# A change to a kernel

A Trainium2 kernel in raw Bass. Each change is traced through the code before it is run; then its result is given, and at the end why.

## The inputs

From the reference program:

~~~python
kernel_name = 'mk_flamingo_gated_d4_seqx_r4_b9c0dd'
~~~

The reference program's inputs, by name, type and shape:

~~~text
x: float32 [4, 1024, 256]
ctx_768: float32 [4, 77, 192]
mask_BxS2_bk0: bool [4, 77]
g_xattn: float32 [4]
g_ffn: float32 [4]
L0_xattn_ln_x_g: float32 [192]
L0_xattn_ln_x_b: float32 [192]
L0_xattn_ln_l_g: float32 [256]
L0_xattn_ln_l_b: float32 [256]
L0_xattn_qn_g: float32 [64]
L0_xattn_kn_g: float32 [64]
L0_xattn_Wq: float32 [256, 256]
L0_xattn_Wkv: float32 [512, 192]
L0_xattn_Wlkv: float32 [512, 256]
L0_xattn_Wo: float32 [256, 256]
L0_xattn_bo: float32 [256]
L0_ffn_router_w: float32 [256, 8]
L0_ffn_router_b: float32 [8]
L0_ffn_expert_w: float32 [8, 256, 256]
L0_ffn_expert_b: float32 [8, 256]
L1_xattn_Wq: float32 [256, 256]
L1_xattn_bq: float32 [256]
L1_xattn_Wk: float32 [192, 256]
L1_xattn_bk: float32 [256]
L1_xattn_Wv: float32 [192, 256]
L1_xattn_bv: float32 [256]
L1_xattn_Wo: float32 [256, 256]
L1_xattn_bo: float32 [256]
L1_ffn_gate_w: float32 [256, 8]
L1_ffn_w1: float32 [8, 256, 128]
L1_ffn_w2: float32 [8, 128, 256]
L1_ffn_w3: float32 [8, 256, 128]
L2_xattn_Wq: float32 [256, 1024]
L2_xattn_Wkv: float32 [192, 2048]
L2_xattn_Wproj: float32 [1024, 256]
L2_xattn_bproj: float32 [256]
L2_ffn_kernel: float32 [256, 256]
L2_ffn_bias: float32 [256]
L2_ffn_a: float32 [256, 16]
L2_ffn_b: float32 [16, 256]
L3_xattn_Wq: float32 [256, 256]
L3_xattn_bq: float32 [256]
L3_xattn_Wk: float32 [192, 256]
L3_xattn_bk: float32 [256]
L3_xattn_Wv: float32 [192, 256]
L3_xattn_bv: float32 [256]
L3_xattn_W1: float32 [256, 512]
L3_xattn_b1: float32 [512]
L3_xattn_W2: float32 [512, 256]
L3_xattn_b2: float32 [256]
L3_ffn_router_w: float32 [8, 256]
L3_ffn_w1: float32 [8, 256, 1024]
L3_ffn_b1: float32 [8, 1024]
L3_ffn_w2: float32 [8, 1024, 256]
L3_ffn_b2: float32 [8, 256]
~~~

## The kernel

This version passes the check below. Parts that the changes do not touch are left out, as marked.

~~~python
from contextlib import ExitStack, contextmanager
import concourse.bass as bass
from concourse import mybir
F32 = mybir.dt.float32
BF16 = mybir.dt.bfloat16
U8 = mybir.dt.uint8
U32 = mybir.dt.uint32
ALU = mybir.AluOpType
ACT = mybir.ActivationFunctionType
AX = mybir.AxisListType
P = 128
B, S, D = 4, 1024, 256
T = S // P
DK = D // P
BLK = 512
NB = S // BLK
TB = BLK // P
M = 77
# ... lines 19 to 21 left out
H0, DH0 = 4, 64
H1, DH1 = 16, 16
H2, DH2 = 16, 64
G = DK
HG = H1 // G
# ... lines 27 to 36 left out
COLS, at = {}, 0
# ... lines 38 to 44 left out
def flamingo_kernel(nc, a, out, upto=8):
    ctx = ExitStack()
    with ctx:
        named = []
        def sb(name, shape, dt=F32, stack=ctx):
            named.append(name)
            name = name if stack is ctx else f"{name}_{len(named)}"
            return stack.enter_context(nc.sbuf_tensor(name, shape, dt))
# ... lines 53 to 55 left out
        def bank(i, n=512):
            return psum[:, 512 * i:512 * i + n]
# ... lines 58 to 64 left out
        def stage(name, count):
# ... lines 66 to 70 left out
                def _(sp):
                    sp.sem_clear(range(old[0].num, old[-1].num + 1))
# ... lines 73 to 76 left out
        ident = sb("ident", [P, P])
# ... lines 78 to 82 left out
        tg = sb("tg", [P, 8])
        neg_half = sb("neg_half", [P, 16])
        rank = sb("rank", [P, T, E])
# ... lines 86 to 92 stand in the diff
        prob = sb("prob", [P, B * T])
        taken = sb("taken", [P, E])
        x = sb("x", [P, T, D])
        xn = sb("xn", [P, T, D])
        xT = sb("xT", [P, DK, S])
# ... lines 98 to 107 left out
        w0_o = wsb("w0_o", [P, DK, D])
# ... lines 109 to 118 left out
        w2_q = wsb("w2_q", [P, DK, H2 * DH2])
        w2_kv = wsb("w2_kv", [P, 2, 2 * H2 * DH2])
        w2_o = wsb("w2_o", [P, H2 * DH2 // P, D])
# ... lines 122 to 138 left out
        def loaded(eng, group):
            eng.wait_ge(*loads[group])
# ... lines 141 to 145 left out
        with stage("prepare", 9) as (block, (zeroed, selected, tanhed, maxed, absmax, scaled,
# ... lines 147 to 179 left out
            def _(pool):
# ... lines 181 to 198 left out
                def choose(ap, op, value, base, pattern, mult):
                    pool.affine_select(out=ap, in_=ap, compare_op=op, fill=value, base=base, pattern=pattern,
                                       channel_multiplier=mult).then_inc(selected, 1)
                choose(ident[:, :], ALU.not_equal, 1.0, 0, [[-1, P]], 1)
                choose(upper[:, :], ALU.is_ge, 0.0, 0, [[1, P]], -1)
                choose(head_of_feature[:, :], ALU.is_ge, 0.0, 0, [[-DH1, HG]], 1)
# ... lines 205 to 211 stand in the diff
                pool.wait_ge(maxed, 1)
                pool.partition_all_reduce(kscale[:, 1:2], kscale[:, 0:1], P,
                                          bass.bass_isa.ReduceOp.max).then_inc(absmax, 1)
            @block.scalar
            def _(act):
                loaded(act, "cols")
                act.activation(tg[:, :], cols[:, COLS["gates"]:COLS["gates"] + 8], ACT.Tanh).then_inc(tanhed, 1)
            @block.vector
            def _(dve):
                dve.memset(zeros[:, :, :], 0.0).then_inc(cleared, 1)
# ... lines 222 to 244 left out
        def tiles_of(c):
            return range(c * TB, (c + 1) * TB)
        def tok(t):
            return slice(t * P, (t + 1) * P)
        def blk(c):
            return slice(c * BLK, (c + 1) * BLK)
# ... lines 251 to 285 left out
                def _(pe):
                    for c in range(NB):
                        for t in tiles_of(c):
                            pe.wait_ge(normed, T * (rounds - 1) + t + 1)
                            for k in range(DK):
                                pe.transpose(bank(DK * c + k)[:, tok(t % TB)], xn[:, t, tok(k)],
                                             ident[:, :]).then_inc(turned, 1)
# ... lines 293 to 302 left out
        def project_stage(name, o_tok, w, group, chunks, gate, c0=0, count=T):
            with stage(name, 4) as (block, (turned, evac, summed, updated)), ExitStack() as tmp:
                oT = sb("oT", [P, 2, chunks, P], stack=tmp)
# ... lines 306 to 327 left out
                def _(act):
                    for t in range(count):
                        act.wait_ge(turned, chunks * (t + 1))
                        if t >= 2:
                            act.wait_ge(summed, t - 1)
                        for i in range(per):
                            n = min(4, chunks - 4 * i)
                            act.activation(oT[:, t % 2, 4 * i:4 * i + n, :],
                                           bank(per * (t % 2) + i, n * P).rearrange("p (k q) -> p k q", q=P),
                                           ACT.Copy).then_inc(evac, 1)
                @block.vector
                def _(dve):
                    for t in range(count):
# ... lines 341 to 346 stand in the diff
                c_tok = sb("c_tok", [M, C], stack=tmp)
                c_nrm = sb("c_nrm", [M, C], stack=tmp)
# ... lines 349 to 384 left out
                def _(pool):
                    pool.wait_ge(stated, 2)
                    pool.tensor_scalar(rs[:, 0:1], mv[:, 1:2], EPS, None, ALU.add).then_inc(added, 1)
                    pool.wait_ge(added, 1)
                    pool.tensor_tensor(rs[:, 1:2], rs[:, 0:1], neg_half[0:M, 0:1], ALU.pow).then_inc(powed, 1)
                @block.tensor
                def _(pe):
                    pe.wait_ge(cs, 16)
                    pe.transpose(bank(0, M), c_tok[:, 0:P], ident[0:M, 0:M])
                    pe.transpose(bank(1, M)[0:C1, :], c_tok[:, P:C], ident[0:M, 0:M]).then_inc(turned, 1)
                    pe.wait_ge(normed, 1)
                    pe.transpose(bank(2, M), c_nrm[:, 0:P], ident[0:M, 0:M])
                    pe.transpose(bank(3, M)[0:C1, :], c_nrm[:, P:C], ident[0:M, 0:M]).then_inc(turned, 1)
                @block.scalar
                def _(act):
                    act.wait_ge(turned, 1)
                    act.activation(ctxT[:, 0, :], bank(0, M), ACT.Copy).then_inc(evac, 1)
                    act.activation(ctxT[0:C1, 1, :], bank(1, M)[0:C1, :], ACT.Copy).then_inc(evac, 1)
                    act.wait_ge(turned, 2)
                    act.activation(cnT[:, 0, :], bank(2, M), ACT.Identity, bias=col("ln_x_b", 0),
                                   scale=col("ln_x_g", 0)).then_inc(evac, 1)
                    act.activation(cnT[0:C1, 1, :], bank(3, M)[0:C1, :], ACT.Identity,
                                   bias=col("ln_x_b", 1)[0:C1, :], scale=col("ln_x_g", 1)[0:C1, :]).then_inc(evac, 1)
        NK0 = T + 1
        KEYS0 = S + M
        def key_rows(j):
            return P if j < T else M
# ... lines 412 to 422 stand in the diff
                @block.tensor
                def _(pe):
                    loaded(pe, "w0")
                    def turn_tile(j):
# ... lines 427 to 434 left out
                        mm.then_inc(turned, 1)
# ... lines 436 to 464 left out
                def _(act):
                    def evacuate(j):
# ... lines 467 to 469 left out
                        if j < T:
                            act.activation(qT[:, :, tok(j)], both[:, 0:DK, :], ACT.Identity,
                                           scale=col("qn_g"), bias=0.0)
                        for i in range(2):
                            r = slice(DH0 * i, DH0 * (i + 1))
                            op = act.activation(kT[r, i::2, j * P:j * P + n], both[r, DK:2 * DK, :], ACT.Identity,
                                                scale=col("kn_g")[r, :], bias=0.0)
                        op.then_inc(evac, 1)
                    for j in range(NK0):
                        n = key_rows(j)
                        lo = 0 if j < T else D
                        act.wait_ge(qk_done, j + 1)
                        if j >= 2:
# ... lines 483 to 490 stand in the diff
                    evacuate(NK0 - 2)
                    evacuate(NK0 - 1)
                @block.vector
                def _(dve):
                    def scale_tile(j):
# ... lines 496 to 498 left out
                        if j >= 2:
                            dve.wait_ge(turned, j - 1)
                        dve.tensor_tensor(qk[0:n, j % 2, h * DH0:].rearrange("p (h d) -> p h d", d=DH0),
                                          qk_bank(j)[0:n, h * DH0:].rearrange("p (h d) -> p h d", d=DH0),
                                          ri[0:n, j, h:].unsqueeze(2).to_broadcast([n, 2 * H0 - h, DH0]),
                                          ALU.mult).then_inc(normed, 1)
                    def bf_tile(j):
                        n = key_rows(j)
                        dve.wait_ge(evac, j + 1)
                        if j < T:
                            dve.tensor_copy(qTb[:, :, tok(j)], qT[:, :, tok(j)])
# ... lines 510 to 516 stand in the diff
                        dve.wait_ge(squared, j + 1)
                        dve.tensor_reduce(ss[0:n, j, h:], sq[0:n, j % 2, h * DH0:].rearrange("p (h d) -> p h d", d=DH0),
                                          AX.X, ALU.add).then_inc(summed, 1)
# ... lines 520 to 527 left out
                def _(pool):
                    for i in range(2):
                        pool.memset(kT[DH0 * (1 - i):DH0 * (2 - i), i::2, :], 0.0).then_inc(cleared, 1)
                    pool.wait_ge(cleared, 2)
                    for j in range(NK0):
                        n = key_rows(j)
                        h = 0 if j < T else H0
                        pool.wait_ge(summed, j + 1)
                        pool.tensor_scalar(fl[0:n, j, h:], ss[0:n, j, h:], 1.0 / DH0, 1e-16, ALU.mult,
                                           ALU.max).then_inc(floored, 1)
# ... lines 538 to 551 stand in the diff
                    return divmod(u, NB)
                def ring(u, j):
                    return bank(3 + (u * R + j + 1) % 3)
                @block.tensor
                def _(pe):
                    def score_max(u, q):
# ... lines 558 to 560 left out
                        if u * TB + q:
                            pe.wait_ge(maxed, u * TB + q)
# ... lines 563 to 578 left out
                    def turn_max(u):
                        pe.wait_ge(maxed, TB * (u + 1))
                        bank_free(u, -1)
                        for q in range(TB):
                            mm = pe.transpose(ring(u, -1)[0:1, tok(q)], mx[:, u % 2, q:q + 1], ident[:, :])
                        mm.then_inc(turned, 1)
                    def scores(u, j):
                        h, c = unit(u)
                        w = key_rows(j)
                        if j == 0:
                            pe.wait_ge(shifted, u + 1)
# ... lines 590 to 592 left out
                        pe.matmul(ring(u, j)[0:w, :], ones_bf[0:1, 0:w], shift[:, u % 2, :],
                                  start=False, stop=True).then_inc(sdone, 1)
                    def values(u, j):
                        h = unit(u)[0]
                        n = u * NK0 + j
                        w = key_rows(j)
# ... lines 599 to 609 stand in the diff
                    for n in range(UNITS * NK0 + 2):
                        u, j = divmod(n, NK0)
                        if u < UNITS:
                            scores(u, j)
# ... lines 614 to 620 left out
                def _(act):
                    for n in range(UNITS * NK0):
                        u, j = divmod(n, NK0)
                        w = key_rows(j)
# ... lines 625 to 631 stand in the diff
                def _(dve):
                    def find_shift(u):
                        for q in range(TB):
                            dve.wait_ge(scored, u * TB + q + 1)
                            dve.tensor_reduce(mx[:, u % 2, q:q + 1], psum[:, 0:KEYS0], AX.X,
                                              ALU.max).then_inc(maxed, 1)
                        dve.wait_ge(turned, u + 1)
                        dve.tensor_scalar(shift[:, u % 2, :], ring(u, -1)[0:1, :], -1.0, None,
                                          ALU.mult).then_inc(shifted, 1)
# ... lines 641 to 651 stand in the diff
                        if u + 1 < UNITS:
                            find_shift(u + 1)
                        outputs(u)
# ... lines 655 to 672 left out
        def moe0_stage():
            with stage("moe0", 10) as (block, (logged, centred, exped, step, weighted, turned, wt_ready,
# ... lines 675 to 722 left out
                def _(dve):
                    chain = chained(dve, step)
                    total, inverse, best, order, gate = (s1[:, i, :] for i in range(5))
# ... lines 726 to 847 left out
                    def update(t):
                        dve.wait_ge(down, PAIRS * (t + 1))
                        dve.scalar_tensor_tensor(out=x[:, t, :], in0=bank(5 + t % 2, D), scalar=tg[:, 5:6],
                                                 in1=x[:, t, :], op0=ALU.mult, op1=ALU.add).then_inc(updated, 1)
# ... lines 852 to 894 left out
                def _(act):
                    for i in range(G * NB):
                        g, c = divmod(i, NB)
                        act.wait_ge(q_done, i + 1)
                        act.activation(qT[:, g, blk(c)], bank(i % 2), ACT.Identity,
                                       bias=col(bq, g)).then_inc(q_evac, 1)
# ... lines 901 to 922 left out
                def _(pool):
                    for g in range(G):
                        pool.tensor_copy(vbig[:, :, g, DH1::DH1 + 1], head_of_row[:, :, :])
                    for i in range(G * NB):
                        g, c = divmod(i, NB)
                        pool.wait_ge(q_evac, i + 1)
                        pool.tensor_copy(qTb[:, g, blk(c)], qT[:, g, blk(c)])
        def small_shift_stage(name, qTb, kbdb, shift, clip):
            with stage(name, 5) as (block, (scored, maxed, capped, turned, shifted)), ExitStack() as tmp:
                mx = sb("mx", [P, T, H1], stack=tmp)
# ... lines 933 to 966 left out
                def _(act):
                    for c in range(NB):
                        act.wait_ge(turned, c + 1)
                        act.activation(shift[:, blk(c)], bank(6 + c)[0:H1, :], ACT.Copy,
                                       scale=-1.0).then_inc(shifted, 1)
# ... lines 972 to 974 left out
                pt = sb("pt", [P, NPT, BLK], stack=tmp)
                rc = sb("rc", [P, 2, TB, HG], stack=tmp)
# ... lines 977 to 1036 left out
        def clipped_attend_stage(name, qT, kbd, vbig, shift, o_tok):
            with stage(name, 7) as (block, (sdone, clipped, shifted, edone, pv, recd, ok)), ExitStack() as tmp:
                NPT = 4
                sc = sb("sc", [P, NPT, BLK], stack=tmp)
                pt = sb("pt", [P, NPT, BLK], stack=tmp)
                rc = sb("rc", [P, 2, TB, HG], stack=tmp)
# ... lines 1043 to 1049 left out
                def _(pe):
                    def scores(n):
# ... lines 1052 to 1059 left out
                    def values(n):
# ... lines 1061 to 1066 left out
                        for q in range(TB):
                            mm = pe.matmul(bank(4 + 2 * (u % 2) + q // 2)[:, VW * (q % 2):VW * (q % 2 + 1)],
                                           pt[0:w, n % NPT, tok(q)], vbig[0:w, ch, g, :],
                                           start=(ch == 0 and q % 2 == 0), stop=(ch == len(CH) - 1),
                                           skip_group_check=True)
# ... lines 1072 to 1078 left out
                def _(act):
                    for n in range(NB * N):
# ... lines 1081 to 1085 left out
                        act.activation(pt[0:w, n % NPT, :], sc[0:w, n % NPT, :], ACT.Exp,
                                       scale=float(DH1) ** -0.5).then_inc(edone, 1)
                @block.vector
                def _(dve):
# ... lines 1090 to 1109 left out
                    for n in range(total):
                        w = CH[where(n)[2]][1]
                        dve.wait_ge(sdone, n + 1)
                        if n >= NPT:
                            dve.wait_ge(edone, n - NPT + 1)
# ... lines 1115 to 1118 left out
                        if n >= len(CH) + 3 and (n - 3) % len(CH) == 0:
                            normalise((n - 3) // len(CH) - 1)
                    subtract(total - 1)
# ... lines 1122 to 1128 stand in the diff
                    for j in range(KC2):
                        for kc, r in enumerate((P, C1)):
                            mm = pe.matmul(bank(j // 4)[:, (j % 4) * M:(j % 4 + 1) * M], w2_kv[0:r, kc, tok(j)],
                                           ctxT[0:r, kc, :], start=(kc == 0), stop=(kc == 1))
                    mm.then_inc(k_done, 1)
                    for i in range(2):
                        for kc, r in enumerate((P, C1)):
                            mm = pe.matmul(bank(2 + i)[0:M, :], ctxT[0:r, kc, :],
                                           w2_kv[0:r, kc, H2 * DH2 + 512 * i:H2 * DH2 + 512 * (i + 1)],
                                           start=(kc == 0), stop=(kc == 1))
                        mm.then_inc(v_done, 1)
                @block.scalar
# ... lines 1141 to 1251 stand in the diff
                @block.tensor
                def _(pe):
                    loaded(pe, "lora")
                    for c in range(NB):
# ... lines 1256 to 1259 left out
                    for t in range(T):
                        if t >= 4:
                            pe.wait_ge(updated, t - 3)
# ... lines 1263 to 1268 left out
                def _(act):
                    for c in range(NB):
                        act.wait_ge(a_done, c + 1)
                        act.activation(lowT[:, c, :], bank(c)[0:16, :], ACT.Copy).then_inc(a_evac, 1)
                @block.vector
                def _(dve):
                    for t in range(T):
                        dve.wait_ge(summed, t + 1)
                        dve.scalar_tensor_tensor(out=x[:, t, :], in0=bank(2 + t % 4, D), scalar=tg[:, 6:7],
                                                 in1=x[:, t, :], op0=ALU.mult, op1=ALU.add).then_inc(updated, 1)
        def mlp3_stage(o_tok):
            with stage("mlp3", 6) as (block, (turned, evac, h_done, h_evac, summed, updated)), ExitStack() as tmp:
                oT = sb("oT", [P, DK, S], stack=tmp)
# ... lines 1282 to 1324 left out
                def _(dve):
                    for t in range(T):
                        dve.wait_ge(summed, t + 1)
                        dve.scalar_tensor_tensor(out=x[:, t, :], in0=bank(6 + t % 2, D), scalar=tg[:, 3:4],
                                                 in1=x[:, t, :], op0=ALU.mult, op1=ALU.add).then_inc(updated, 1)
# ... lines 1330 to 1335 left out
                before = sb("before", [P, T + 1, E], stack=tmp)
# ... lines 1337 to 1340 left out
                def _(sp):
                    sp.dma_start(residual.rearrange("(b t p) d -> b p t d", p=P, t=T)[bass.ds(b, 1)]
                                 .rearrange("o p t d -> p (o t) d"), x[:, :, :]).then_inc(saved, 16)
                    sp.wait_ge(saved, 16)
# ... lines 1345 to 1357 left out
                def _(act):
                    act.wait_ge(centred, 1)
                    act.activation(ex[:, :, :], lg[:, :, :], ACT.Exp).then_inc(exped, 1)
# ... lines 1361 to 1398 left out
                def _(pool):
                    pool.wait_ge(placed, 1)
                    for t in range(T):
                        pool.indirect_dma_start(out=slots_in, out_offset=bass.IndirectOffsetOnAxis(
                            ap=to[:, t:t + 1], axis=0), in_=xn[:, t, :], in_offset=None,
                            bounds_check=SLOTS - 1, oob_is_err=False).then_inc(sent, 16)
                    pool.wait_ge(sent, b * (16 * T) + 16 * T)
# ... lines 1406 to 1453 left out
                def _(act):
                    for n in range(2 * FC):
                        half, f = divmod(n, FC)
                        act.wait_ge(up_done, n + 1)
                        act.activation(hT[:, f, half * HALF:(half + 1) * HALF], bank(4 + n % 2, HALF), ACT.Gelu,
                                       bias=b1[:, f:f + 1]).then_inc(gelued, 1)
# ... lines 1460 to 1468 left out
        def expert_loads(sp, e, buf, loading):
            w1, w2, b1, b2, tk = buf
# ... lines 1471 to 1503 left out
                def _(pool):
                    pool.wait_ge(indexed, 1)
                    for t in range(T):
                        pool.indirect_dma_start(out=got[:, t, :], out_offset=None, in_=slots_out,
                                                in_offset=bass.IndirectOffsetOnAxis(ap=idx[:, t:t + 1], axis=0),
                                                bounds_check=SLOTS - 1, oob_is_err=True).then_inc(fetched[t], 16)
# ... lines 1510 to 1513 left out
        with nc.Fori(0, B) as b:
# ... lines 1515 to 1517 left out
            with ExitStack() as tmp:
                qT = sb("qT0", [P, DK, S], stack=tmp)
# ... lines 1520 to 1529 stand in the diff
            if upto > 2:
                norm_stage("norm2", bias_row="bo1")
                with ExitStack() as tmp:
# ... lines 1533 to 1536 left out
                project_stage("project1", xn, w1_o, "w1", DK, 1)
            if upto > 3:
                norm_stage("norm3")
                moe1_stage()
# ... lines 1541 to 1557 stand in the diff
            if upto > 6:
                norm_stage("norm6", bias_row="b2_3")
                with ExitStack() as tmp:
# ... lines 1561 to 1571 left out
                    def _(sp):
                        sp.dma_start(out.rearrange("(b t p) d -> b p t d", p=P, t=T)[bass.ds(b, 1)]
                                     .rearrange("o p t d -> p (o t) d"), x[:, :, :]).then_inc(dumped, 16)
                        sp.wait_ge(dumped, 16)
                        for group in loads:
                            loaded(sp, group)
# ... lines 1578 to 1588 left out
                    def _(sp):
                        expert_loads(sp, 0, bufs[0], loading)
                        sp.wait_ge(loading, 16 * 5)
# ... lines 1592 to 1641 left out
~~~

## The check

Each version is built for the chip and then run in the instruction-level simulator with its race detector on. The run must end, and the outputs must be finite and agree with the reference within bounds. A version can fail by a data race, a semaphore race, a deadlock, NaN or inf, wrong values, a read of memory that it has not written, or a refusal by the build. The simulator fills memory that was never written with NaN and refuses most reads of bytes that still belong to an earlier tile. The race detector takes semaphore waits and drains, with what follows from them, as order. Queue order serves between TensorE's matmuls and transposes, except in the row-tile case below; on another engine it does not order a compute instruction's write after an earlier compute instruction's read, whatever the distance. It also counts as data races, when nothing orders them, two engines on one PSUM bank and 32-partition quadrant, reads included; two matmuls from different row tiles of one tiling mode into one bank and quadrant; and two Pool instructions in which different Q7 cores both read or both write the same 16 partitions, the cores being counted from each operand's start partition. A wait on an engine's compute instruction covers its earlier compute instructions. Most reads of SBUF or PSUM bytes last written under another tensor's name are refused, padding included.

## Change 1, to the kernel above

~~~diff
--- before.py
+++ after.py
@@ -86,7 +86,7 @@
         head_of_feature = sb("head_of_feature", [P, HG])
         head_of_row = sb("head_of_row", [P, len(CH), HG])
         pick_row = sb("pick_row", [H1, G, GM], BF16)
-        pick2 = sb("pick2", [H2, H2, M], BF16)
+        pick2 = sb("pick2", [2, 2, M], BF16)
         mask_col = sb("mask_col", [M, 1])
         mask_row = sb("mask_row", [1, M], BF16)
         slot = sb("slot", [P, B * T], U32)
@@ -205,7 +205,7 @@
                 choose(head_of_row[:, :, :], ALU.is_ge, 0.0, 0, [[P, len(CH)], [-M, HG]], 1)
                 choose(pick_row[:, :, :].rearrange("p g (h m) -> p g h m", m=M), ALU.not_equal, 1.0, 0,
                        [[-HG, G], [-1, HG], [0, M]], 1)
-                choose(pick2[:, :, :], ALU.not_equal, 1.0, 0, [[-1, H2], [0, M]], 1)
+                choose(pick2[:, :, :], ALU.not_equal, 1.0, 0, [[-1, 2], [0, M]], 1)
                 pool.wait_ge(selected, 6)
                 choose(head_of_feature[:, :], ALU.is_ge, 0.0, DH1 - 1, [[DH1, HG]], -1)
                 choose(head_of_row[:, :, :], ALU.is_ge, 0.0, M - 1, [[-P, len(CH)], [M, HG]], -1)
@@ -341,6 +341,29 @@
                         dve.wait_ge(summed, t + 1)
                         dve.scalar_tensor_tensor(out=x[:, c0 + t, :], in0=bank(6 + t % 2, D), scalar=tg[:, gate:gate + 1],
                                                  in1=x[:, c0 + t, :], op0=ALU.mult, op1=ALU.add).then_inc(updated, 1)
+        def project_T_stage(name, oT, w, group, chunks, gate):
+            with stage(name, 2) as (block, (summed, updated)):
+                @block.tensor
+                def _(pe):
+                    loaded(pe, group)
+                    for t in range(T):
+                        if t >= 4:
+                            pe.wait_ge(updated, t - 3)
+                        for k in range(chunks):
+                            mm = pe.matmul(bank(t % 4, D), oT[:, k, tok(t)], w[:, k, :],
+                                           start=(k == 0), stop=(k == chunks - 1))
+                        mm.then_inc(summed, 1)
+                @block.vector
+                def _(dve):
+                    for t in range(T):
+                        dve.wait_ge(summed, t + 1)
+                        dve.scalar_tensor_tensor(out=x[:, t, :], in0=bank(t % 4, D), scalar=tg[:, gate:gate + 1],
+                                                 in1=x[:, t, :], op0=ALU.mult, op1=ALU.add).then_inc(updated, 1)
+        def halves(h):
+            return (slice(64 * (h % 2), 64 * (h % 2) + 64), slice(64 - 64 * (h % 2), 128 - 64 * (h % 2)))
+        NPT = 4
+        def probs(n):
+            return xn[:, 2 * (n % NPT):2 * (n % NPT) + 2, :].rearrange("p t d -> p (t d)")
         def load_stage(b):
             with stage("load", 11) as (block, (xs, cs, ms, stated, added, powed, normed, masked, turned,
                                                evac, rep)), ExitStack() as tmp:
@@ -412,11 +435,12 @@
         def qkv0_stage(qT, kT, qTb, kTb, v_aug):
             with stage("qkv0", 11) as (block, (qk_done, v_done, squared, summed, floored, powed, normed, turned,
                                                evac, v_evac, cleared)), ExitStack() as tmp:
-                sq = sb("sq", [P, 2, 2 * D], stack=tmp)
+                sq = xn[:, 0:4, :].rearrange("p (i z) d -> p i (z d)", i=2)
+                qk = xn[:, 4:8, :].rearrange("p (i z) d -> p i (z d)", i=2)
                 ss = sb("ss", [P, NK0, 2 * H0], stack=tmp)
                 fl = sb("fl", [P, NK0, 2 * H0], stack=tmp)
                 ri = sb("ri", [P, NK0, 2 * H0], stack=tmp)
-                qk = sb("qk", [P, 2, 2 * D], stack=tmp)
+                v_pairs = v_aug[:, :, :, :].rearrange("p j (k i) (z d) -> p (j k) (i z) d", i=2, z=2)
                 QB = 3
                 def qk_bank(j):
                     return bank((0, 1, 6)[j % QB])
@@ -483,8 +507,8 @@
                             act.wait_ge(summed, j - 1)
                         act.activation(sq[0:n, j % 2, lo:], qk_bank(j)[0:n, lo:], ACT.Square).then_inc(squared, 1)
                         act.wait_ge(v_done, j + 1)
-                        act.activation(v_aug[0:n, j, :, 0:DH0],
-                                       bank(2 + j % 2, D)[0:n, :].rearrange("p (h d) -> p h d", d=DH0),
+                        act.activation(v_pairs[0:n, j * DK:(j + 1) * DK, 0::3, :],
+                                       bank(2 + j % 2, D)[0:n, :].rearrange("p (k i d) -> p k i d", i=2, d=DH0),
                                        ACT.Copy).then_inc(v_evac, 1)
                         if j >= 2:
                             evacuate(j - 2)
@@ -510,7 +534,7 @@
                         for i in range(2):
                             r = slice(DH0 * i, DH0 * (i + 1))
                             dve.tensor_copy(kTb[r, :, j * P:j * P + n], kT[r, i::2, j * P:j * P + n])
-                    dve.memset(v_aug[:, :, :, DH0:DH0 + 1], 1.0)
+                    dve.memset(v_pairs[:, :, 1:3, :], 1.0)
                     for j in range(NK0):
                         n = key_rows(j)
                         h = 0 if j < T else H0
@@ -538,14 +562,12 @@
                         pool.wait_ge(floored, j + 1)
                         pool.tensor_tensor(ri[0:n, j, h:], fl[0:n, j, h:], neg_half[0:n, h:2 * H0],
                                            ALU.pow).then_inc(powed, 1)
-        def attend0_stage(qT, kT, qTb, kTb, v_aug, o_tok):
+        def attend0_stage(qT, kT, qTb, kTb, v_aug, oT):
             with stage("attend0", 9) as (block, (scored, maxed, turned, shifted, sdone, edone, pv, ok,
                                                  recd)), ExitStack() as tmp:
                 mx = sb("mx", [P, 2, TB], stack=tmp)
                 shift = sb("shift", [1, 2, BLK], BF16, stack=tmp)
-                NPT = 4
-                pt = sb("pt", [P, NPT, BLK], stack=tmp)
-                rc = sb("rc", [P, 2, TB], stack=tmp)
+                rc = sb("rc", [P, BLK], stack=tmp)
                 UNITS = H0 * NB
                 R = NK0 + 1
                 def unit(u):
@@ -599,11 +621,8 @@
                         pe.wait_ge(edone, n + 1)
                         if j == 0 and u >= 2:
                             pe.wait_ge(ok, u - 1)
-                        for q in range(TB):
-                            mm = pe.matmul(bank(6 + u % 2)[:, q * (DH0 + 1):(q + 1) * (DH0 + 1)],
-                                           pt[0:w, n % NPT, tok(q)], v_aug[0:w, j, h, :],
-                                           start=(j == 0 and q == 0), stop=(j == NK0 - 1), skip_group_check=True)
-                        mm.then_inc(pv, 1)
+                        pe.matmul(bank(6 + u % 2), v_aug[0:w, j, h, :], probs(n)[0:w, :],
+                                  start=(j == 0), stop=(j == NK0 - 1)).then_inc(pv, 1)
                     for q in range(TB):
                         score_max(0, q)
                     turn_max(0)
@@ -625,7 +644,7 @@
                         act.wait_ge(sdone, n + 1)
                         if n >= NPT:
                             act.wait_ge(pv, n - NPT + 1)
-                        act.activation(pt[0:w, n % NPT, :], ring(u, j)[0:w, :], ACT.Exp,
+                        act.activation(probs(n)[0:w, :], ring(u, j)[0:w, :], ACT.Exp,
                                        scale=float(DH0) ** -0.5,
                                        bias=(mask_col[:, 0:1] if j == T else 0.0)).then_inc(edone, 1)
                 @block.vector
@@ -641,11 +660,12 @@
                     def outputs(u):
                         h, c = unit(u)
                         dve.wait_ge(pv, NK0 * (u + 1))
-                        o = bank(6 + u % 2, TB * (DH0 + 1)).rearrange("p (q d) -> p q d", d=DH0 + 1)
-                        dve.reciprocal(rc[:, u % 2, :].unsqueeze(2), o[:, :, DH0:DH0 + 1]).then_inc(recd, 1)
+                        mine, sums = halves(h)
+                        if u:
+                            dve.wait_ge(ok, u)
+                        dve.reciprocal(rc[mine, :], bank(6 + u % 2)[sums, :]).then_inc(recd, 1)
                         dve.wait_ge(recd, u + 1)
-                        dve.tensor_tensor(o_tok[:, c * TB:(c + 1) * TB, h * DH0:(h + 1) * DH0], o[:, :, 0:DH0],
-                                          rc[:, u % 2, :].unsqueeze(2).to_broadcast([P, TB, DH0]),
+                        dve.tensor_tensor(oT[mine, h // 2, blk(c)], bank(6 + u % 2)[mine, :], rc[mine, :],
                                           ALU.mult).then_inc(ok, 1)
                     find_shift(0)
                     for u in range(UNITS):
@@ -1122,7 +1142,8 @@
                     normalise(NB * G - 1)
         KC2 = H2 * DH2 // P
         def kv2_stage(kT, kTb, v_aug):
-            with stage("kv2", 4) as (block, (k_done, k_evac, v_done, v_evac)):
+            with stage("kv2", 5) as (block, (k_done, k_evac, v_done, v_evac, cleared)):
+                v_pairs = v_aug[:, :, :].rearrange("p (k i) (z d) -> p k (i z) d", i=2, z=2)
                 @block.tensor
                 def _(pe):
                     loaded(pe, "w2")
@@ -1141,111 +1162,188 @@
                 def _(act):
                     act.wait_ge(k_done, 1)
                     for i in range(2):
-                        act.activation(kT[:, 4 * i:4 * i + 4, :], bank(i, 4 * M).rearrange("p (j m) -> p j m", m=M),
-                                       ACT.Copy).then_inc(k_evac, 1)
-                @block.vector
-                def _(dve):
-                    dve.memset(v_aug[:, :, DH2:DH2 + 1], 1.0)
+                        for p in range(2):
+                            r = slice(DH2 * p, DH2 * (p + 1))
+                            act.activation(kT[r, 8 * i + p:8 * i + 8:2, :],
+                                           bank(i, 4 * M)[r, :].rearrange("p (j m) -> p j m", m=M),
+                                           ACT.Copy).then_inc(k_evac, 1)
+                @block.vector
+                def _(dve):
+                    dve.wait_ge(cleared, 3)
                     for i in range(2):
                         dve.wait_ge(v_done, i + 1)
-                        dve.tensor_copy(v_aug[:, 8 * i:8 * i + 8, 0:DH2],
-                                        bank(2 + i)[0:M, :].rearrange("p (h d) -> p h d", d=DH2)).then_inc(v_evac, 1)
+                        dve.tensor_copy(v_pairs[0:M, 4 * i:4 * i + 4, 0::3, :],
+                                        bank(2 + i)[0:M, :].rearrange("p (k i d) -> p k i d", i=2, d=DH2)
+                                        ).then_inc(v_evac, 1)
                 @block.gpsimd
                 def _(pool):
-                    pool.wait_ge(k_evac, 2)
-                    pool.tensor_copy(kTb[:, :, :], kT[:, :, :])
-        def attend2_stage(c, qT, qTb, kT, kTb, v_aug, o_tok):
-            with stage("attend2", 12) as (block, (q_done, q_evac, q_bf, scored, maxed, turned, shifted, sdone,
-                                                  edone, pv, recd, ok)), ExitStack() as tmp:
-                mx = sb("mx", [P, TB, H2], stack=tmp)
-                shift = sb("shift", [H2, BLK], BF16, stack=tmp)
-                NPT = 2
-                pt = sb("pt", [M, NPT, BLK], stack=tmp)
-                rc = sb("rc", [P, 2, TB], stack=tmp)
-                HB = 4
-                def head(h):
-                    return slice(DH2 * (h % 2), DH2 * (h % 2) + DH2), h // 2
-                def heads_of(i):
-                    return range(2 * HB * (i % 2) + i // 2, 2 * HB * (i % 2) + i // 2 + 2 * HB, 2)
+                    pool.memset(v_aug[:, :, :], 1.0).then_inc(cleared, 1)
+                    for p in range(2):
+                        pool.memset(kT[DH2 * (1 - p):DH2 * (2 - p), p::2, :], 0.0).then_inc(cleared, 1)
+                    pool.wait_ge(cleared, 3)
+                    pool.memset(xn[:, :, :], 0.0).then_inc(cleared, 1)
+                    pool.wait_ge(cleared, 4)
+                    pool.wait_ge(k_evac, 4)
+                    for p in range(2):
+                        r = slice(DH2 * p, DH2 * (p + 1))
+                        pool.tensor_copy(kTb[r, :, :], kT[r, p::2, :]).then_inc(cleared, 1)
+                    pool.wait_ge(cleared, 6)
+        def attend2_stage(kT, kTb, v_aug):
+            with stage("attend2", 14) as (block, (q_done, q_evac, q_bf, scored, maxed, turned, shifted, sdone,
+                                                  edone, pv, recd, ok, summed,
+                                                  updated)), ExitStack() as tmp:
+                qT = sb("qT2", [P, 3, BLK], stack=tmp)
+                qTb = sb("qTb2", [P, 3, BLK], BF16, stack=tmp)
+                oT = sb("oT2", [P, KC2, BLK], stack=tmp)
+                mx = sb("mx", [P, TB, 2], stack=tmp)
+                shift = sb("shift", [2, BLK], BF16, stack=tmp)
+                rc = sb("rc", [P, BLK], stack=tmp)
+                UNITS = NB * KC2
                 @block.tensor
                 def _(pe):
-                    for j in range(KC2):
-                        if j >= 2:
-                            pe.wait_ge(q_evac, j - 1)
-                        for k in range(DK):
-                            mm = pe.matmul(bank(4 + j % 2), w2_q[:, k, tok(j)], xT[:, k, blk(c)],
-                                           start=(k == 0), stop=(k == DK - 1))
+                    def queries(u):
+                        c, k = divmod(u, KC2)
+                        if u:
+                            pe.wait_ge(q_evac, u)
+                        for kc in range(DK):
+                            mm = pe.matmul(bank(0), w2_q[:, kc, tok(k)], xT[:, kc, blk(c)],
+                                           start=(kc == 0), stop=(kc == DK - 1))
                         mm.then_inc(q_done, 1)
-                    pe.wait_ge(q_bf, KC2)
-                    for t in range(TB):
-                        for i in range(H2 // HB):
-                            n = t * (H2 // HB) + i
-                            if n >= 4:
-                                pe.wait_ge(maxed, n - 3)
-                            for s, h in enumerate(heads_of(i)):
-                                r, k = head(h)
-                                mm = pe.matmul(bank(i)[:, s * M:(s + 1) * M], qTb[r, k, tok(t)],
+                    def score_max(u):
+                        k = u % KC2
+                        pe.wait_ge(q_bf, u + 1)
+                        for i in range(2):
+                            r = halves(i)[0]
+                            if u:
+                                pe.wait_ge(maxed, 2 * (u - 1) + i + 1)
+                            for t in range(TB):
+                                mm = pe.matmul(bank(1 + i)[:, t * M:(t + 1) * M], qTb[r, u % 3, tok(t)],
                                                kTb[r, k, :], start=True, stop=True, skip_group_check=True)
                             mm.then_inc(scored, 1)
-                    pe.wait_ge(maxed, TB * (H2 // HB))
-                    for t in range(TB):
-                        mm = pe.transpose(bank(0)[0:H2, tok(t)], mx[:, t, :], ident[:, :])
-                    mm.then_inc(turned, 1)
-                    pe.wait_ge(shifted, 1)
-                    pe.wait_ge(q_evac, KC2)
-                    def scores(h):
-                        r, k = head(h)
-                        if h >= 2:
-                            pe.wait_ge(edone, h - 1)
-                        pe.matmul(bank(6 + h % 2)[0:M, :], kT[r, k, :], qT[r, k, :], start=True, stop=False)
-                        pe.matmul(bank(6 + h % 2)[0:M, :], pick2[:, h, :], shift[:, :], start=False,
+                    def turn_max(u):
+                        pe.wait_ge(maxed, 2 * (u + 1))
+                        if u:
+                            pe.wait_ge(shifted, u)
+                        for t in range(TB):
+                            mm = pe.transpose(bank(3)[0:2, tok(t)], mx[:, t, :], ident[:, :])
+                        mm.then_inc(turned, 1)
+                    def scores(u, i):
+                        k = u % KC2
+                        n = 2 * u + i
+                        if i == 0:
+                            pe.wait_ge(shifted, u + 1)
+                        if n >= 2:
+                            pe.wait_ge(edone, n - 1)
+                        pe.matmul(bank(4 + i)[0:M, :], kT[:, 2 * k + i, :], qT[:, u % 3, :], start=True, stop=False)
+                        pe.matmul(bank(4 + i)[0:M, :], pick2[:, i, :], shift[:, :], start=False,
                                   stop=True).then_inc(sdone, 1)
-                    def values(h):
-                        pe.wait_ge(edone, h + 1)
-                        if h >= 2:
-                            pe.wait_ge(ok, h - 1)
-                        for q in range(TB):
-                            mm = pe.matmul(bank(4 + h % 2)[:, q * (DH2 + 1):(q + 1) * (DH2 + 1)],
-                                           pt[:, h % NPT, tok(q)], v_aug[:, h, :], start=True, stop=True)
-                        mm.then_inc(pv, 1)
-                    for h in range(H2 + 1):
-                        if h < H2:
-                            scores(h)
-                        if h:
-                            values(h - 1)
+                    def values(u, i):
+                        n = 2 * u + i
+                        pe.wait_ge(edone, n + 1)
+                        if n >= 2:
+                            pe.wait_ge(ok, n - 1)
+                        if u >= KC2 and u % KC2 == 0:
+                            pe.wait_ge(updated, TB * (u // KC2))
+                        pe.matmul(bank(6 + i), v_aug[:, 2 * (u % KC2) + i, :], probs(n), start=True,
+                                  stop=True).then_inc(pv, 1)
+                    def project(c):
+                        pe.wait_ge(ok, 2 * KC2 * (c + 1))
+                        for t in tiles_of(c):
+                            if t % TB >= 2:
+                                pe.wait_ge(updated, t - 1)
+                            for k in range(KC2):
+                                mm = pe.matmul(bank(6 + t % 2, D), oT[:, k, tok(t % TB)], w2_o[:, k, :],
+                                               start=(k == 0), stop=(k == KC2 - 1))
+                            mm.then_inc(summed, 1)
+                    loaded(pe, "w2")
+                    queries(0)
+                    queries(1)
+                    score_max(0)
+                    turn_max(0)
+                    for u in range(UNITS):
+                        scores(u, 0)
+                        if u + 1 < UNITS:
+                            score_max(u + 1)
+                        scores(u, 1)
+                        if u and u % KC2 == 0:
+                            project(u // KC2 - 1)
+                        values(u, 0)
+                        if u + 2 < UNITS:
+                            queries(u + 2)
+                        if u + 1 < UNITS:
+                            turn_max(u + 1)
+                        values(u, 1)
+                    project(NB - 1)
                 @block.scalar
                 def _(act):
-                    for j in range(KC2):
-                        act.wait_ge(q_done, j + 1)
-                        act.activation(qT[:, j, :], bank(4 + j % 2), ACT.Copy).then_inc(q_evac, 1)
-                    for h in range(H2):
-                        act.wait_ge(sdone, h + 1)
-                        if h >= NPT:
-                            act.wait_ge(pv, h - NPT + 1)
-                        act.activation(pt[:, h % NPT, :], bank(6 + h % 2)[0:M, :], ACT.Exp,
-                                       scale=float(DH2) ** -0.5).then_inc(edone, 1)
-                @block.vector
-                def _(dve):
-                    for j in range(KC2):
-                        dve.wait_ge(q_evac, j + 1)
-                        dve.tensor_copy(qTb[:, j, :], qT[:, j, :]).then_inc(q_bf, 1)
-                    for t in range(TB):
-                        for i in range(H2 // HB):
-                            dve.wait_ge(scored, t * (H2 // HB) + i + 1)
-                            hs = heads_of(i)
-                            dve.tensor_reduce(mx[:, t, hs[0]:hs[-1] + 1:2],
-                                              bank(i, HB * M).rearrange("p (h m) -> p h m", m=M),
+                    def queries(u):
+                        act.wait_ge(q_done, u + 1)
+                        if u >= 3:
+                            act.wait_ge(sdone, 2 * (u - 2))
+                            act.wait_ge(q_bf, u - 2)
+                        act.activation(qT[:, u % 3, :], bank(0), ACT.Copy).then_inc(q_evac, 1)
+                    def shift_rows(u):
+                        act.wait_ge(turned, u + 1)
+                        if u:
+                            act.wait_ge(sdone, 2 * u)
+                        act.activation(shift[:, :], bank(3)[0:2, :], ACT.Copy, scale=-1.0).then_inc(shifted, 1)
+                    queries(0)
+                    queries(1)
+                    shift_rows(0)
+                    for u in range(UNITS):
+                        for i in range(2):
+                            n = 2 * u + i
+                            act.wait_ge(sdone, n + 1)
+                            if n >= NPT:
+                                act.wait_ge(pv, n - NPT + 1)
+                            act.activation(probs(n)[0:M, :], bank(4 + i)[0:M, :], ACT.Exp,
+                                           scale=float(DH2) ** -0.5).then_inc(edone, 1)
+                        if u + 2 < UNITS:
+                            queries(u + 2)
+                        if u + 1 < UNITS:
+                            shift_rows(u + 1)
+                @block.gpsimd
+                def _(pool):
+                    for u in range(UNITS):
+                        pool.wait_ge(q_evac, u + 1)
+                        if u >= 3:
+                            pool.wait_ge(scored, 2 * (u - 2))
+                        pool.tensor_copy(qTb[:, u % 3, :], qT[:, u % 3, :]).then_inc(q_bf, 1)
+                @block.vector
+                def _(dve):
+                    def largest(u):
+                        for i in range(2):
+                            dve.wait_ge(scored, 2 * u + i + 1)
+                            if u:
+                                dve.wait_ge(turned, u)
+                            dve.tensor_reduce(mx[:, :, i], bank(1 + i, TB * M).rearrange("p (t m) -> p t m", m=M),
                                               AX.X, ALU.max).then_inc(maxed, 1)
-                    dve.wait_ge(turned, 1)
-                    dve.tensor_scalar(shift[:, :], bank(0)[0:H2, :], -1.0, None, ALU.mult).then_inc(shifted, 1)
-                    for h in range(H2):
-                        dve.wait_ge(pv, h + 1)
-                        o = bank(4 + h % 2, TB * (DH2 + 1)).rearrange("p (q d) -> p q d", d=DH2 + 1)
-                        dve.reciprocal(rc[:, h % 2, :].unsqueeze(2), o[:, :, DH2:]).then_inc(recd, 1)
-                        dve.wait_ge(recd, h + 1)
-                        dve.tensor_tensor(o_tok[:, :, h * DH2:(h + 1) * DH2], o[:, :, 0:DH2],
-                                          rc[:, h % 2, :].unsqueeze(2).to_broadcast([P, TB, DH2]),
+                    def outputs(u, i):
+                        n = 2 * u + i
+                        mine, sums = halves(i)
+                        dve.wait_ge(pv, n + 1)
+                        if i == 0 and u >= KC2 and u % KC2 == 0:
+                            dve.wait_ge(summed, TB * (u // KC2))
+                        if n >= 2:
+                            dve.wait_ge(ok, n - 1)
+                        dve.reciprocal(rc[mine, :], bank(6 + i)[sums, :]).then_inc(recd, 1)
+                        dve.wait_ge(recd, n + 1)
+                        dve.tensor_tensor(oT[mine, u % KC2, :], bank(6 + i)[mine, :], rc[mine, :],
                                           ALU.mult).then_inc(ok, 1)
+                    def update(c):
+                        for t in tiles_of(c):
+                            dve.wait_ge(summed, t + 1)
+                            dve.scalar_tensor_tensor(out=x[:, t, :], in0=bank(6 + t % 2, D), scalar=tg[:, 2:3],
+                                                     in1=x[:, t, :], op0=ALU.mult, op1=ALU.add).then_inc(updated, 1)
+                    largest(0)
+                    for u in range(UNITS):
+                        if u + 1 < UNITS:
+                            largest(u + 1)
+                        if u and u % KC2 == 0:
+                            update(u // KC2 - 1)
+                        outputs(u, 0)
+                        outputs(u, 1)
+                    update(NB - 1)
         def lora_stage():
             with stage("lora", 4) as (block, (a_done, a_evac, summed, updated)), ExitStack() as tmp:
                 lowT = sb("lowT", [16, NB, BLK], stack=tmp)
@@ -1520,10 +1618,10 @@
                 kT = sb("kT0", [P, H0, KEYS0 + 3], stack=tmp)
                 qTb = sb("qTb0", [P, DK, S], BF16, stack=tmp)
                 kTb = sb("kTb0", [P, DK, KEYS0 + 3], BF16, stack=tmp)
-                v_aug = sb("v0", [P, NK0, H0, DH0 + 1], stack=tmp)
+                v_aug = sb("v0", [P, NK0, H0, 2 * DH0], stack=tmp)
                 qkv0_stage(qT, kT, qTb, kTb, v_aug)
-                attend0_stage(qT, kT, qTb, kTb, v_aug, xn)
-            project_stage("project0", xn, w0_o, "w0", DK, 0)
+                attend0_stage(qT, kT, qTb, kTb, v_aug, xT)
+            project_T_stage("project0", xT, w0_o, "w0", DK, 0)
             if upto > 1:
                 norm_stage("norm1")
                 moe0_stage()
@@ -1541,17 +1639,11 @@
             if upto > 4:
                 norm_stage("norm4", bias_row="bproj")
                 with ExitStack() as tmp:
-                    kT = sb("kT2", [P, KC2, M], stack=tmp)
+                    kT = sb("kT2", [P, H2, M], stack=tmp)
                     kTb = sb("kTb2", [P, KC2, M], BF16, stack=tmp)
-                    v_aug = sb("v2", [M, H2, DH2 + 1], stack=tmp)
-                    qT = sb("qT2", [P, KC2, BLK], stack=tmp)
-                    o_tok = sb("o2", [P, TB, H2 * DH2], stack=tmp)
+                    v_aug = sb("v2", [P, H2, 2 * DH2], stack=tmp)
                     kv2_stage(kT, kTb, v_aug)
-                    for c in range(NB):
-                        with ExitStack() as tmp2:
-                            qTb = sb("qTb2", [P, KC2, BLK], BF16, stack=tmp2)
-                            attend2_stage(c, qT, qTb, kT, kTb, v_aug, o_tok)
-                        project_stage("project2", o_tok, w2_o, "w2", KC2, 2, c * TB, TB)
+                    attend2_stage(kT, kTb, v_aug)
             if upto > 5:
                 norm_stage("norm5", bias_row="bias2")
                 lora_stage()
~~~

### Trace

1. The hunks, in order.
- `pick2` shrinks to `[2, 2, M]` bf16, with its `choose` pattern.
- New `project_T_stage` (banks 0 to 3, `summed`, `updated`), `halves`, `NPT = 4`, and `probs(n)`, a view of `xn`.
- `qkv0`: `sq` and `qk` become views of `xn`. `v_aug` widens to `2 * DH0` and is written through `v_pairs`.
- `attend0`: `probs` replaces `pt`. One matmul per key tile goes into `bank(6 + u % 2)`, `rc` is `[P, BLK]`, and the output goes to `xT`.
- `kv2`: `kT` is zero-padded per head. New Pool memsets use `cleared`.
- `attend2` is rewritten as one stage over 16 units, banks 0 to 7, 14 semaphores.
- Call sites and shapes.

2. `pick2`. The select value is partition minus head index, filled with 1.0 where it is zero, so row i picks head i. The memset before `choose` is left out.

3. Views. `xn[:, 0:4, :]` gives `[P, 2, 512]`, matching `2 * D`, and `qk` takes tiles 4 to 7, disjoint from it. The printed `qkv0` lines read `xn` nowhere else; the projection matmuls are left out. `probs(n)` takes tiles 0-1, 2-3, 4-5, 6-7 for n % 4 = 0 to 3, 512 floats each. All bytes stay under the name `xn`.

4. `v_pairs` in `qkv0`. Index `(i z)` runs 0 to 3. `0::3` selects 0 and 3: an even head holds v in columns 0:64, an odd head in 64:128. The memset `1:3` fills the other halves with ones, disjoint from the ScalarE copy. The matmul output for an even head then has values on partitions 0:64 and sums on 64:128, and `halves(0)` gives `mine` 0:64, `sums` 64:128. An odd head mirrors this. Head h lands in `oT[mine, h // 2]`, feature 64h onward, which is the row order of `w0_o`.

5. `attend0` outputs. Are the shifted partitions legal? `reciprocal(rc[mine, :], bank[sums, :])` has a single input, from PSUM, and both operands start at 0 or 64 through dim 0. The equal-start rule of the Trainium skill (VectorE: DVE Perf Modes) concerns two SBUF inputs. The `tensor_tensor` has one PSUM input and one SBUF input, both at `mine`. Does the single `rc` get overwritten early? `dve.wait_ge(ok, u)` precedes the reciprocal, and `wait_ge(recd, u + 1)` precedes the multiply. The bank returns to TensorE by `pe.wait_ge(ok, u - 1)`. `probs` reuse is held by `act.wait_ge(pv, n - NPT + 1)`, with `pv` still one per key tile. The reads use `[0:w]` only. `project_T_stage` at t = 4 waits `updated >= 1` for bank 0 and at t = 7 waits for 4 for bank 3, both correct.

6. `kv2`, Pool against ScalarE. Pool writes `pool.memset(kT[DH2 * (1 - p):DH2 * (2 - p), p::2, :], 0.0)`: partitions 64:128 of even heads, 0:64 of odd heads. ScalarE writes `kT[r, 8 * i + p:8 * i + 8:2, :]`: partitions 0:64 of even heads, 64:128 of odd heads. The bytes are disjoint and together cover `kT`. `k_evac` reaches 4, as awaited.

7. `kv2`, Pool against Pool. The check counts two Pool instructions in which different cores write the same 16 partitions, cores counted from the start partition.
- `memset(v_aug[:, :, :], 1.0)` starts at partition 0, so cores 4 to 7 write partitions 64:128.
- The next, p = 0, starts at partition 64, so cores 0 to 3 write partitions 64:128.
- No wait stands between them; `pool.wait_ge(cleared, 3)` comes after all three.

Does the `qkv0` pair show such a case to be harmless? Its two memsets write 64:128 and 0:64, different partitions, and `pool.wait_ge(cleared, 2)` separates them from the start-0 `tensor_scalar` that follows, which touches other tensors. That wait has no data purpose and fits a rule that goes by partitions, not by tensor. In `kv2` the wait for 3 before the `xn` memset serves the same purpose, but the first pair has none. The Trainium skill (GPSIMD Engine Reference) states that consecutive Pool instructions are no barrier between cores. As the check is worded, this pair is a data race on every schedule.

The p = 1 memset starts at 0, the same cores as the `v_aug` memset. The two `kTb` copies cover disjoint halves, after the wait for 4.

8. `kv2`, VectorE. `dve.wait_ge(cleared, 3)` orders the v copies after the ones. Could the count 3 be met by the fourth increment? That memset sits behind Pool's own wait for 3, so no. VectorE reads banks 2 and 3 after `v_done`; at i = 0 TensorE may write bank 3, a different bank.

9. `attend2`, rows past M. `values` contracts over all 128 partitions of `probs(n)`. Rows 77:128 are zero from the `xn` memset and Exp writes only `[0:M]`, so the ones in `v_aug` rows 77:128 add nothing.

10. `attend2` banks.
- Bank 0: `queries(u)` waits `q_evac >= u`.
- Banks 1, 2: `maxed >= 2(u-1)+i+1`. The row tiles at 0 and 64 use separate banks, 308 columns each.
- Bank 3: `shifted >= u`.
- Banks 4, 5: `edone >= n - 1` covers Exp n − 2.
- Banks 6, 7: `ok >= n - 1`. At u = 8, `project(0)` waits `ok >= 16`, t = 2 waits `updated >= 1`, and `values(8, 0)` waits `updated >= 4`.
- `oT[:, 0]` is rewritten at u = 8 after `summed >= 4`.

11. `attend2` SBUF rings. `qT` slot 0 at u = 3 waits `sdone >= 2` and `q_bf >= 1`, the readers of unit 0. `qTb` waits `scored >= 2`. `mx` waits `turned >= u`, `shift` waits `sdone >= 2u`. `rc[mine]` for n was last read at n − 2, covered by `ok >= n - 1`.

12. Cycles. TensorE trip 0: `scores(0, 0)` needs `shifted` 1, given by `shift_rows(0)`. `score_max(1)` needs `q_bf` 2 and `maxed` 2, both from the prologue. `queries(2)` needs `q_evac` 2. `turn_max(1)` needs `maxed` 4 from `largest(1)`, which precedes `outputs(0, 0)`. ScalarE runs both Exps before `queries(2)`. At u = 8 VectorE runs `largest(9)`, fed by `score_max(9)` before `project(0)`, then `update(0)`. At u = 15 `project(1)` waits `ok >= 32`, reached. No cycle appears.

13. Space. `v0` grows from 9360 to 18432 bytes, while `sq` and `qk` (8192) and `pt` (8192) go. The layer 2 set is 4928 + 1232 + 8192 + 6144 + 3072 + 16384 + 2048 plus small tiles, about 43 KiB, against the former `qT2`, `o2` and `qTb2` of 40 KiB plus others. No growth of note.

14. Weighing. The attention rewrites close on their waits and layouts, and the build has no printed cause to refuse. The one open fault is step 7: unordered Pool memsets writing partitions 64:128 from different cores. It is certain on every schedule if the rule spans tensors, as its wording and the `qkv0` wait indicate. The forecast is a data race in `kv2`.

Verdict before the run: it fails with a data race (chance of passing: 27 in 100).

### Result

The version failed with a data race.

~~~text
RaceCondition: Serialization hazard (Pool instruction with Q7 core 4 writing SBUF partitions 64-79 then Pool instruction with Q7 core 0 writing SBUF partitions 64-79): the earlier instruction is Pool instruction #100 and engine Pool is only synchronized with Pool instructions through #99 when the current instruction issues; two Q7 cores both reading, or both writing, the same 16 SBUF partitions at the same time can corrupt data and hang the Pool engine (seen on trn2 hardware). Make the Pool engine wait for the earlier instruction's completion before it issues the current one.
Earlier instruction:
I-4043 :  PL Memset out=[dt.float32@v2_104_set:[[2048, 128], [1, 2048]]] mode=Const constant=1065353216  update:S[stage_0_4]++1
Current instruction:
I-4044 :  PL Memset out=[dt.float32@kT2_102_set+78848:[[1232, 64], [154, 8], [1, 77]]] mode=Const constant=0  update:S[stage_0_4]++1
~~~

## Trying a fix

Step 7 found this fault. Pool #100 is its ones memset of `v2_104_set`, core 4 on partitions 64-79; I-4044 is the p = 0 memset of `kT2_102_set`, core 0 there. The repair can supply a wait on `cleared` between them; no other printed Pool pair that needs one lacks it.

~~~diff
--- before.py
+++ after.py
@@ -1179,4 +1179,5 @@
                 def _(pool):
                     pool.memset(v_aug[:, :, :], 1.0).then_inc(cleared, 1)
+                    pool.wait_ge(cleared, 1)
                     for p in range(2):
                         pool.memset(kT[DH2 * (1 - p):DH2 * (2 - p), p::2, :], 0.0).then_inc(cleared, 1)
~~~

The wait for 1 completes the `v_aug` memset before either `kT` memset issues. The counts 3, 4 and 6 stay, and both later increments toward 3 follow the new wait, so no semaphore race or cycle arises. The two `kT` memsets use different partitions. No space is added. What remains is a fault hidden behind this one, most likely in the rewritten `attend2`, whose rings and counts close on reading. Chance of passing: 84 in 100.

The patched version passed the check.

The run confirms that the wait for 1 removes the reported race and that no second fault shows in the simulator; the patched version was not run on a chip. The patch cures the fault. It gives up the overlap between cores of the `v_aug` memset and the `kT` memsets. The p = 1 memset did not need the order, since it starts at partition 0 too; issued before the wait, it would keep its overlap.

## Why change 1 failed

The deciding rule comes from the check and the message: cores count from each operand's start partition, and two cores may not both write, or both read, the same 16 partitions unordered, even in different tensors. Before the change `kv2_stage` was safe because its Pool block held one instruction, `pool.tensor_copy(kTb[:, :, :], kT[:, :, :])`, behind `pool.wait_ge(k_evac, 2)`. The message reports corruption and hangs on trn2.

The trace in hindsight. Step 7 decided it. One figure is false: in step 13 the layer 2 set sums to 42000 bytes, or 43056 with `mx` and `shift`, which is about 42 KiB and not 43; its conclusion stands. Step 12 wrongly places `project(1)` at u = 15, since `project(NB - 1)` is called after the loop; its wait is as stated. Step 7 inferred the purpose of `pool.wait_ge(cleared, 2)`. The message settles step 14's doubt: the rule spans tensors, `v2` against `kT2`. Steps 2 and 3 rested on left-out lines, step 9 on the left-out stage ordering, and step 13 formed no total for the whole of SBUF. The trace named no second fault. The patched version keeps the attention code of steps 4, 5 and 9 to 12 unchanged, and its pass settles them for the simulator alone.

To carry over. When a change adds Pool compute instructions, compare the start partition of each operand with those of the Pool instructions not yet ordered against it, in any tensor. Where two both write, or both read, the same partitions from different starts, this check needs a wait or a drain between them.
